# A change to a kernel

A Trainium2 kernel in raw Bass. Each change is traced through the code before it is run; then its result is given, and at the end why.

## The inputs

From the reference program:

~~~python
kernel_name = 'mk_rec_standalone_d1_rec_r8_b27c3e'
~~~

The reference program's inputs, by name, type and shape:

~~~text
r_x: float32 [2048, 256, 32]
r_y: float32 [2048, 256]
r_error0: float32 [2048]
r_gate0: float32 [2048, 8]
L0_rec_We: float32 [32, 24]
L0_rec_Ue: float32 [32, 24]
L0_rec_be: float32 [24]
L0_rec_Wx: float32 [8, 32, 32]
L0_rec_Ws: float32 [8, 32, 32]
L0_rec_bk: float32 [8, 32]
L0_rec_enc_w1: float32 [500, 64]
L0_rec_enc_b1: float32 [64]
L0_rec_enc_w2: float32 [64, 16]
L0_rec_enc_b2: float32 [16]
L0_rec_gate_w: float32 [16, 8]
L0_rec_gate_b: float32 [8]
L0_rec_lstm_wih1: float32 [16, 64]
L0_rec_lstm_whh1: float32 [16, 64]
L0_rec_lstm_b1: float32 [64]
L0_rec_lstm_wih2: float32 [16, 64]
L0_rec_lstm_whh2: float32 [16, 64]
L0_rec_lstm_b2: float32 [64]
~~~

## The kernel

This version passes the check below. Parts that the changes do not touch are left out, as marked.

~~~python
from contextlib import ExitStack
import numpy as np
import concourse.bass as bass
import concourse.mybir as mybir
from concourse.alu_op_type import AluOpType as ALU
FP32, FP16 = mybir.dt.float32, mybir.dt.float16
ACT = mybir.ActivationFunctionType
AX = mybir.AxisListType.X
BATCH, STEPS, D_IN = 2048, 256, 32
MEM, C, S, TRAJ, H, ENC = 20, 8, 32, 24, 16, 64
P = 128
GROUPS = 2
HF, Q = 2, 4
TILES = HF * Q
GB = TILES * P
COLS = HF * P
INP = TRAJ + 1
NS = C * S
PER_TILE = 5
HT = MEM // PER_TILE
HROWS = PER_TILE * INP
WINDOW = 10
LOOPS = (STEPS - 1) // PER_TILE
DEPTH = 3
TABLE = 2 * MEM + 3
PADDED = STEPS + PER_TILE - 1
ZR = Q * TRAJ
ER = Q * INP
Z_AT = COLS
HALF = P // 2
TENSOR_HEAD = 0
ENTRY_ROWS = (slice(0, HALF), slice(HALF, ER))
HIST_INC = 16 * Q
CAND_ORDER = (3, 0, 1, 2)
FIRST_HALF = (0, 0)
PIECES = ((0, 0), (1, 0), (0, 1))
assert 1 + LOOPS * PER_TILE == STEPS and HT * PER_TILE == MEM
def recurrent_kernel(nc, x_l, y_l, y, error0, gate0, w, ident_c, columns_c, ind_c, out):
    ctx = ExitStack()
    with ctx:
        def sb(name, shape, dt=FP32):
            return ctx.enter_context(nc.sbuf_tensor(name, shape, dt))
        def ps(name):
            return ctx.enter_context(nc.psum_tensor(name, [P, 512], FP32))
        def sem(name):
            return ctx.enter_context(nc.semaphore(name))
        ident = sb("ident", [P, P])
        columns = sb("columns", [P, 6])
        set_scale = [columns[:, c:c + 1] for c in range(2)]
        err_rows, be_col, enc1_bias, enc2_bias = (columns[:, c:c + 1] for c in range(2, 6))
        indicator = sb("indicator", [P, 512], FP16)
        ones16 = sb("ones16", [P, P], FP16)
        w_we = sb("w_we", [P, ER])
        w_ue = sb("w_ue", [P, ER])
# ... lines 55 to 61 left out
        w_enc2 = sb("w_enc2", [P, 2 * H])
        cell_w = [sb(f"cell_w{n}", [P, HF, 4, HALF]) for n in range(2)]
        gate_w = sb("gate_w", [P, HF, Q * C])
        bias_stage = sb("bias_stage", [4, 2, P])
        bias_low = sb("bias_low", [4, 2, P], FP16)
        cell_bias = sb("cell_bias", [P, 2, P], FP16)
        gate_bias_stage = sb("gate_bias_stage", [1, TILES * C])
        gate_bias_low = sb("gate_bias_low", [1, TILES * C], FP16)
        gate_bias = sb("gate_bias", [P, TILES * C], FP16)
# ... lines 71 to 83 left out
        cell_in = [sb(f"cell_in{n}", [P, GROUPS, HF, P]) for n in range(2)]
        gates = [sb(f"gates{n}", [P, GROUPS, 5, P]) for n in range(2)]
        added = [sb(f"added{n}", [P, GROUPS, 2, P]) for n in range(2)]
# ... lines 87 to 106 left out
        a_ps = [ps(f"a_ps{g}") for g in range(GROUPS)]
        chain = [ps(f"chain{g}") for g in range(GROUPS)]
        s_load, s_biases, s_table, s_zero, s_parts, s_fix, s_prep, s_ready = (
            sem(n) for n in ("s_load", "s_biases", "s_table", "s_zero", "s_parts", "s_fix", "s_prep", "s_ready"))
# ... lines 111 to 120 left out
        q_mulpool = [sem(f"q_mulpool{q}") for q in range(2)]
        q_cand = [sem(f"q_cand{q}") for q in range(Q)]
        q_mul = [sem(f"q_mul{pair}") for pair in range(2)]
        q_cps, q_gates, q_added, q_cell, q_tanhc, q_h = (
            [sem(f"q_{n}{c}") for c in range(2)]
            for n in ("cps", "gates", "added", "cell", "tanhc", "h"))
        (q_hnext, q_logps, q_peak, q_logit, q_exp, q_total, q_recip, q_share, q_fresh, q_gate,
         q_errsum, q_theta, q_onetheta, q_kept, q_pred, q_ring, q_predout) = (
            sem(f"q_{n}") for n in ("hnext", "logps", "peak", "logit", "exp", "total", "recip", "share",
                                    "fresh", "gate", "errsum", "theta", "onetheta", "kept", "pred",
                                    "ring", "predout"))
        q_out_gate = [sem(f"q_out_gate{c}") for c in range(2)]
# ... lines 133 to 135 left out
        def x_slot(u):
            return (1 + u) % PER_TILE
        def w_slot(u):
            return u % PER_TILE
        def run_phases(eng, phase, turn_start=None, head_slot=None):
            items = [None] * DEPTH
            for p in range(GROUPS):
                items = [(p, p + 1, -1)] + items[:DEPTH - 1]
                phase(items, None)
            with nc.Fori(0, LOOPS, engines=[eng.engine], hint_back_edge=True, head_slot=head_slot) as turn:
                base = eng.snap(turn * (GROUPS * PER_TILE))
                extra = turn_start(turn) if turn_start else None
                items = [(g, eng.snap(base + (g + 1)), -1) for g in reversed(range(GROUPS))]
                for u in range(PER_TILE):
                    for g in range(GROUPS):
                        n = eng.snap(base + (GROUPS * (u + 1) + g + 1))
                        items = [(g, n, u)] + items[:DEPTH - 1]
                        phase(items, extra)
            items = [(g, GROUPS * (STEPS - 1) + g + 1, -1) for g in reversed(range(GROUPS))]
            for p in range(DEPTH - 1):
                items = [None] + items[:DEPTH - 1]
                phase(items, "end")
        def load_by(eng):
            def load(dst, src):
                eng.dma_start(dst, src).then_inc(s_load, 16)
                loads[0] += 16
            return load
        loads = [0]
        low_rows, high_rows = slice(0, HALF), slice(HALF, P)
        CELL0_OUT = (low_rows, high_rows)
        CELL1_OUT = (high_rows, low_rows)
        AGENT_ROWS = (high_rows, low_rows)
        @block.sync
        def _(sp):
# ... lines 170 to 183 left out
                sp.dma_start(y_rows[ZR:ER, t, :, :].rearrange("p g b -> p (g b)"), y_l[Q * t:Q * t + Q, :])\
                    .then_inc(s_y[t], 16)
            sp.wait_ge(s_parts, 1)
            sp.dma_start(cell_bias[4:8, :, :], bias_low[0:4, :, :]).then_inc(s_fix, 16)
            sp.dma_start(gate_bias[1:2, :], gate_bias_low[0:1, :]).then_inc(s_fix, 16)
            sp.dma_start(cand_bias[1:P:D_IN, :], cand_bias_low[0:P:D_IN, :]).then_inc(s_fix, 16)
            def history_weights(slot, start):
                sp.dma_start(w_hist[:, slot, :, :, :],
                             enc1_table[:, bass.ds(start, HT, PER_TILE), :, :])\
                    .then_inc(s_wh[slot], 16)
            sp.wait_ge(s_ready, 1)
            history_weights(w_slot(-1), PER_TILE)
            history_weights(0, PER_TILE + 1)
            history_weights(1, PER_TILE + 2)
            def turn_start(turn):
                here = sp.snap((turn % HT) * BATCH)
                after = sp.snap(((turn + 1) % HT) * BATCH)
                table = sp.snap((turn % HT) * PER_TILE)
                ahead_x = sp.snap(turn * (PER_TILE * P))
                ahead_y = sp.snap(turn * (PER_TILE * Q))
                return here, after, table, ahead_x, ahead_y
# ... lines 205 to 245 left out
        @block.tensor
        def _(pe):
            pe.wait_ge(s_ready, 1)
            pe.wait_ge(s_fix, 16 * 3)
            def state_transpose(item, hf):
                g, n, u = item
                for pair in range(2):
                    pe.wait_ge(q_sum[hf][pair], n)
                last = nc.tensor.matmul(chain[g][:, P * hf:P * hf + P],
                                        state[:, g, hf, :, :].rearrange("p q s -> p (q s)"),
                                        ident[:, :], is_transpose=True, start=False, stop=True,
                                        skip_group_check=True)
                if hf == HF - 1:
                    last.then_inc(q_trps, 1)
            def x_wait(item, extra):
                g, n, u = item
                if g == 0:
                    pe.wait_ge(s_x[x_slot(u)], extra[0][u] if extra else 16)
            def encoded_x(item, extra):
                g, n, u = item
                x_wait(item, extra)
                pe.wait_ge(q_mul[1], n)
                for rows in ENTRY_ROWS:
                    nc.tensor.matmul(chain[g][rows, Z_AT:Z_AT + COLS], w_we[:, rows], x_sb[:, x_slot(u), g, :],
                                     start=True, stop=False, skip_group_check=True)
            def encoded_s(item):
                g, n, u = item
                pe.wait_ge(q_st, n)
                for rows in ENTRY_ROWS:
                    last = nc.tensor.matmul(chain[g][rows, Z_AT:Z_AT + COLS], w_ue[:, rows], state_t[:, g, :],
                                            start=False, stop=True, skip_group_check=True)
                last.then_inc(q_zps, 1)
            def quarter(t, q):
                return t[D_IN * q:D_IN * q + D_IN]
            def candidates_bias(item):
                g, n, u = item
                for q in CAND_ORDER:
                    pe.wait_ge(q_cand[q], n)
                for q in range(Q):
                    rows = slice(D_IN * q, D_IN * q + D_IN)
                    nc.tensor.matmul(cand_ps[q][:, :], ones16[rows, :], cand_bias[rows, :],
                                     start=True, stop=False, skip_group_check=True)
            def candidates_x(item):
                g, n, u = item
                for hf in range(HF):
                    for q in range(Q):
                        rows = slice(D_IN * q, D_IN * q + D_IN)
                        nc.tensor.matmul(cand_ps[q][:, NS * hf:NS * hf + NS],
                                         x_sb[rows, x_slot(u), g, P * hf:P * hf + P], w_x[rows, :],
                                         start=False, stop=False, skip_group_check=True)
# ... lines 296 to 304 left out
            def history_waits(item, extra):
                g, n, u = item
                if g == 0:
                    pe.wait_ge(s_wh[w_slot(u)], extra[1][u] if extra else 16)
                if extra:
                    pe.wait_ge(s_hist[g], extra[2][u])
            def history(item, kk, first=0, end=len(PIECES)):
                g, n, u = item
                k = HT - 1 - kk
                for t in range(first, end):
                    wp, xp = PIECES[t]
                    for half in range(2):
                        at = GB * g + 512 * half
                        nc.tensor.matmul(a_ps[g][ENC * half:ENC * half + ENC, :],
                                         w_hist[0:HROWS, w_slot(u), kk, wp, :],
                                         hist[0:HROWS, xp, k, at:at + 512],
                                         start=(kk == 0 and t == 0), stop=False, skip_group_check=True)
            def encoder1_now(item):
                g, n, u = item
                pe.wait_ge(q_err, n)
                pe.wait_ge(q_enc, n)
                for p in range(2):
                    for rows in CELL0_OUT:
                        last = nc.tensor.matmul(a_ps[g][rows, COLS * p:COLS * p + COLS], w_now[0:ER, p, rows],
                                                entry[0:ER, g, :], start=False, stop=True,
                                                skip_group_check=True)
                last.then_inc(q_aps, 1)
            def encoder2(item):
                g, n, u = item
                pe.wait_ge(q_a, n)
                for p in range(2):
                    for hf in range(HF):
                        at = AGENT_ROWS[hf].start + 2 * H * p
                        last = nc.tensor.matmul(a_ps[g][at:at + 2 * H, 0:P], w_enc2[:, :],
                                                a_sb[:, g, COLS * p + P * hf:COLS * p + P * hf + P],
                                                start=True, stop=True, skip_group_check=True)
                last.then_inc(q_inps, 1)
            def bias_of_cell(item, c):
                g, n, u = item
                if c == 0:
                    pe.wait_ge(q_enc, n)
                    pe.wait_ge(q_rl, n)
                else:
                    pe.wait_ge(q_out_gate[0], n)
                    pe.wait_ge(q_gates[0], n)
                for rows in CELL0_OUT:
                    nc.tensor.matmul(chain[g][rows, :], cell_bias[:, c, rows], indicator[:, :],
                                     start=True, stop=False, skip_group_check=True)
            def cell_gates(item, c):
                g, n, u = item
                if c == 0:
                    pe.wait_ge(q_in, n)
                    pe.wait_ge(q_in_high, n)
                    pe.wait_ge(q_hnext, n)
                else:
                    pe.wait_ge(q_h[0], n)
                for r in range(4):
                    for hf in range(HF):
                        rows = (CELL0_OUT, CELL1_OUT)[c][hf]
                        last = nc.tensor.matmul(chain[g][rows, P * r:P * r + P], cell_w[c][:, hf, r, :],
                                                cell_in[c][:, g, hf, :], start=False, stop=True,
                                                skip_group_check=True)
                last.then_inc(q_cps[c], 1)
            def logit_bias(item):
                g, n, u = item
                pe.wait_ge(q_out_gate[1], n)
                pe.wait_ge(q_gates[1], n)
                for rows in CELL0_OUT:
                    nc.tensor.matmul(chain[g][rows, 0:TILES * C], ones16[:, rows], gate_bias[:, :],
                                     start=True, stop=False, skip_group_check=True)
            def gate_logits(item):
                g, n, u = item
                pe.wait_ge(q_h[1], n)
                for hf in range(HF):
                    for rows in CELL0_OUT:
# ... lines 380 to 384 left out
            def turn_start(turn):
                x_count = [pe.snap(turn * 16 + 16)] * (PER_TILE - 1) + [pe.snap(turn * 16 + 32)]
                w_count = x_count
                entries = [pe.snap(turn * (HIST_INC * PER_TILE) + HIST_INC * (1 + u)) for u in range(PER_TILE)]
                return x_count, w_count, entries
            def phase(items, extra):
# ... lines 391 to 395 left out
                    history(cur, 2, 1, 3)
                    history(cur, 3, 0, 1)
                    encoded_s(cur)
                if new:
                    history_waits(new, extra)
                    history(new, 0, 0, 1)
                if cur:
                    history(cur, 3, 1, 2)
                if old:
                    logit_bias(old)
                if new:
                    history(new, 0, 1, 2)
                if old:
                    gate_logits(old)
                if cur:
                    history(cur, 3, 2, 3)
                    encoder1_now(cur)
                    bias_of_cell(cur, 0)
                if new:
                    history(new, 0, 2, 3)
                    history(new, 1, 0, 2)
# ... lines 417 to 425 left out
                if new:
                    encoded_x(new, extra)
                if cur:
                    bias_of_cell(cur, 1)
                    cell_gates(cur, 1)
            run_phases(pe, phase, turn_start, {pe.engine: TENSOR_HEAD})
        @block.scalar
        def _(act):
            load = load_by(act)
            act.dma_start(enc1_stage, w["encoder"]).then_inc(s_table, 16)
            act.dma_start(bias_stage[:, :, :].rearrange("r n b -> r (n b)"), w["biases"]).then_inc(s_biases, 16)
            act.dma_start(gate_bias_stage[:, :], w["gate_b"]).then_inc(s_biases, 16)
            for n in range(2):
                load(cell_w[n][:, :, :, :].rearrange("p h r b -> p (h r b)"), w[f"cell{n}"])
            load(w_now[:, :, :].rearrange("p a b -> p (a b)"), w["now"])
            load(w_enc2[:, :], w["enc2"])
            load(gate_w[:, :, :].rearrange("p h c -> p (h c)"), w["gate_w"])
            load(indicator[:, :], ind_c)
            load(gate[:, :, :, :], gate0.rearrange("(g j p) c -> p g j c", g=GROUPS, p=P))
            act.dma_start(ys[:, :, :], y.rearrange("(n p) t -> p n t", p=P)).then_inc(s_ys, 16)
            act.wait_ge(s_ready, 1)
            def state_take(item):
                g, n, u = item
                act.wait_ge(q_trps, n)
                nc.scalar.activation(state_t[:, g, :], chain[g][:, 0:COLS], ACT.Copy).then_inc(q_st, 1)
            def encoded(item):
                g, n, u = item
                act.wait_ge(q_zps, n)
                nc.scalar.activation(entry[0:ZR, g, :], chain[g][0:ZR, Z_AT:Z_AT + COLS], ACT.Tanh,
                                     bias=be_col[0:ZR, 0:1]).then_inc(q_enc, 1)
            def at_least_zero(item):
                g, n, u = item
                act.wait_ge(q_zps, n)
                nc.scalar.activation(clamped[ZR:ER, g, :], chain[g][ZR:ER, Z_AT:Z_AT + COLS], ACT.Relu)\
                    .then_inc(q_rl, 1)
            def entry_high(item):
                g, n, u = item
                act.wait_ge(q_err, n)
                act.wait_ge(q_enc, n)
                nc.scalar.activation(entry_parts[0:ER, g, 0, :], entry[0:ER, g, :], ACT.Copy)\
                    .then_inc(q_eh, 1)
            def encoder1(item):
                g, n, u = item
                act.wait_ge(q_aps, n)
                nc.scalar.activation(a_sb[:, g, :], a_ps[g][:, :], ACT.Relu, bias=enc1_bias[:, 0:1])\
                    .then_inc(q_a, 1)
            def agent_input(item, hf):
                g, n, u = item
                rows = AGENT_ROWS[hf]
                act.wait_ge(q_inps, n)
                nc.scalar.activation(cell_in[0][rows, g, hf, :], a_ps[g][rows, 0:P], ACT.Relu,
                                     bias=enc2_bias[rows, 0:1]).then_inc(q_in, 1)
            def candidates(item, q):
                g, n, u = item
                if q == CAND_ORDER[0]:
                    act.wait_ge(q_candps, n)
                if q // 2 == 1:
                    act.wait_ge(q_mul[1], n)
                else:
                    act.wait_ge(q_mulpool[q], n)
                ins = nc.scalar.activation(cand[:, g, q // 2, :, q % 2, :, :].rearrange("p h s c -> p h (s c)"),
                                           cand_ps[q][:, :].rearrange("p (h k) -> p h k", h=HF), ACT.Tanh)
                ins.then_inc(q_cand[q], 1)
            def cell_tanhs(item, c):
                g, n, u = item
                act.wait_ge(q_cps[c], n)
                nc.scalar.activation(gates[c][:, g, 1:4, :].rearrange("p r b -> p (r b)"), chain[g][:, P:4 * P],
                                     ACT.Tanh).then_inc(q_gates[c], 1)
            def cell_tanh_out(item, c):
                g, n, u = item
                nc.scalar.activation(gates[c][:, g, 0, :], chain[g][:, 0:P], ACT.Tanh).then_inc(q_out_gate[c], 1)
            def value_tanh(item, c):
                g, n, u = item
                act.wait_ge(q_cell[c], n)
                nc.scalar.activation(tanh_c[c][:, g, :], gates[c][:, g, 4, :], ACT.Tanh, scale=0.5)\
                    .then_inc(q_tanhc[c], 1)
            def next_hidden(item, hf):
                g, n, u = item
                rows = CELL0_OUT[hf]
                if hf == 0:
                    act.wait_ge(q_h[0], n)
                last = nc.scalar.activation(cell_in[0][rows, g, hf, :], cell_in[1][rows, g, hf, :], ACT.Copy)
                if hf == HF - 1:
                    last.then_inc(q_hnext, 1)
            def exponentials(item):
                g, n, u = item
                act.wait_ge(q_logit, n)
                nc.scalar.activation(expd[:, g, :, :], logit[:, g, :, :], ACT.Exp).then_inc(q_exp, 1)
            def phase(items, extra):
# ... lines 515 to 530 left out
                    exponentials(cur)
                if new:
                    encoder1(new)
                if cur:
                    next_hidden(cur, 0)
                if new:
                    agent_input(new, 0)
                    cell_tanhs(new, 0)
                if cur:
                    next_hidden(cur, 1)
                if new:
                    cell_tanh_out(new, 0)
                    value_tanh(new, 0)
                    candidates(new, 3)
            run_phases(act, phase)
        @block.vector
        def _(dve):
            V = nc.vector
            V.memset(err_ring[:, :, :], 0.5).then_inc(s_zero, 1)
            V.memset(ones[:, :], 1.0)
            V.memset(ones16[:, :], 1.0)
            V.memset(cell_bias[:, :, :], 0.0)
            V.memset(gate_bias[:, :], 0.0)
            V.memset(cell_in[0][:, :, :, :], 0.0).then_inc(q_hnext, GROUPS)
            V.memset(cell_in[1][:, :, :, :], 0.0)
            V.memset(entry[:, :, :], 0.0)
# ... lines 557 to 561 left out
                    V.memset(state[:, :, hf, 2 * pair:2 * pair + 2, :], 0.0).then_inc(q_sum[hf][pair], GROUPS)
            V.memset(share[:, :, :], 0.0).then_inc(s_prep, 1)
            dve.wait_ge(s_prep, 1)
            dve.wait_ge(s_biases, 16 * 3)
            steps = [1]
            def link(ins):
                steps[0] += 1
                ins.then_inc(s_prep, 1)
                dve.wait_ge(s_prep, steps[0])
            link(V.tensor_copy(cand_bias[:, :], bk_stage))
            link(V.tensor_tensor(cand_bias_low[:, :], bk_stage, cand_bias[:, :], ALU.subtract))
            rows = bias_stage[0:3, :, :]
            link(V.tensor_scalar(rows, rows, 0.5, None, ALU.mult))
            link(V.tensor_copy(cell_bias[0:4, :, :], bias_stage[0:4, :, :]))
            link(V.tensor_tensor(bias_low[0:4, :, :], bias_stage[0:4, :, :], cell_bias[0:4, :, :], ALU.subtract))
            link(V.tensor_copy(gate_bias[0:1, :], gate_bias_stage[0:1, :]))
            V.tensor_tensor(gate_bias_low[0:1, :], gate_bias_stage[0:1, :], gate_bias[0:1, :], ALU.subtract)\
                .then_inc(s_parts, 1)
# ... lines 580 to 583 left out
                link(V.tensor_tensor(enc1_table[:, start:start + m, 1, :], enc1_stage[:, 0:m, :],
                                     enc1_table[:, start:start + m, 0, :], ALU.subtract))
            dve.wait_ge(s_load, loads[0])
            for hf in range(HF):
                own = cell_w[0][:, hf, :, :]
                link(V.tensor_scalar(own[:, 0:3], own[:, 0:3], set_scale[hf], 0.5, ALU.mult, ALU.mult))
                link(V.tensor_scalar(own[:, 3:4], own[:, 3:4], set_scale[hf], None, ALU.mult))
# ... lines 591 to 605 left out
            def error_sum(item):
                g, n, u = item
                dve.wait_ge(q_ring, n)
                V.tensor_reduce(err_sum[:, g, :], err_ring[:, TILES * g:TILES * g + TILES, :], AX,
                                ALU.add, apply_absolute_value=True).then_inc(q_errsum, 1)
            def thetas(item):
                g, n, u = item
                dve.wait_ge(q_errsum, n)
                V.tensor_scalar(theta[:, g, :], err_sum[:, g, :], 2.5 / WINDOW, 1.0, ALU.mult, ALU.min)\
                    .then_inc(q_theta, 1)
            def error_rows_wait(item, extra):
                g, n, u = item
                if g == 0:
                    dve.wait_ge(s_y[x_slot(u)], extra[0][u] if u >= 0 else 16)
            def errors(item):
                g, n, u = item
                dve.wait_ge(q_rl, n)
                V.scalar_tensor_tensor(entry[ZR:ER, g, :], clamped[ZR:ER, g, :], 1.0,
                                       y_rows[ZR:ER, x_slot(u), g, :], ALU.min, ALU.subtract)\
                    .then_inc(q_err, 1)
            def cell_terms(item, c):
                g, n, u = item
                dve.wait_ge(q_gates[c], n)
                V.scalar_tensor_tensor(added[c][:, g, :, :], gates[c][:, g, 1:3, :], 1.0,
                                       gates[c][:, g, 3:5, :], ALU.add, ALU.mult).then_inc(q_added[c], 1)
            def cell_value(item, c):
                g, n, u = item
                dve.wait_ge(q_added[c], n)
                V.scalar_tensor_tensor(gates[c][:, g, 4, :], added[c][:, g, 1, :], 0.5,
                                       added[c][:, g, 0, :], ALU.mult, ALU.add).then_inc(q_cell[c], 1)
            def new_hidden(item, c, hf):
                g, n, u = item
                rows = (CELL0_OUT, CELL1_OUT)[c][hf]
                if hf == FIRST_HALF[c]:
                    dve.wait_ge(q_tanhc[c], n)
                    dve.wait_ge(q_out_gate[c], n)
                last = V.scalar_tensor_tensor(cell_in[1][rows, g, hf, :], gates[c][rows, g, 0, :], 1.0,
                                              tanh_c[c][rows, g, :], ALU.add, ALU.mult)
                if hf != FIRST_HALF[c]:
                    last.then_inc(q_h[c], 1)
            def agent_input(item, hf):
                g, n, u = item
                rows = AGENT_ROWS[hf]
                dve.wait_ge(q_inps, n)
                V.tensor_scalar(cell_in[0][rows, g, hf, :], a_ps[g][rows, 0:P], enc2_bias[rows, 0:1], 0.0,
                                ALU.add, ALU.max).then_inc(q_in_high, 1)
            def over_c(t, g):
                return t[:, g, :].rearrange("p (j o) -> p j o", o=1).to_broadcast([P, TILES, C])
            def gate_ps(g):
                return chain[g][:, TILES * C:2 * TILES * C].rearrange("p (j c) -> p j c", c=C)
            def logits_of(g):
                return chain[g][:, 0:TILES * C].rearrange("p (j c) -> p j c", c=C)
            def peaks(item):
                g, n, u = item
                dve.wait_ge(q_logps, n)
                V.tensor_reduce(peak[:, g, :], logits_of(g), AX, ALU.max).then_inc(q_peak, 1)
            def below_peak(item):
                g, n, u = item
                dve.wait_ge(q_peak, n)
                V.tensor_tensor(logit[:, g, :, :], logits_of(g), over_c(peak, g), ALU.subtract)\
                    .then_inc(q_logit, 1)
            def totals(item):
                g, n, u = item
                dve.wait_ge(q_exp, n)
                V.tensor_reduce(total[:, g, :], expd[:, g, :, :], AX, ALU.add).then_inc(q_total, 1)
            def reciprocals(item):
                g, n, u = item
                dve.wait_ge(q_total, n)
                V.reciprocal(recip[:, g, :], total[:, g, :]).then_inc(q_recip, 1)
            def shares(item):
                g, n, u = item
                dve.wait_ge(q_recip, n)
                V.tensor_tensor(share[:, g, :], recip[:, g, :], theta[:, g, :], ALU.mult).then_inc(q_share, 1)
            def fresh_gate(item):
                g, n, u = item
                dve.wait_ge(q_share, n)
                V.tensor_tensor(fresh[:, g, :, :], expd[:, g, :, :], over_c(share, g), ALU.mult)\
                    .then_inc(q_fresh, 1)
            def new_gate(item):
                g, n, u = item
                dve.wait_ge(q_fresh, n)
                dve.wait_ge(q_kept, n)
                V.tensor_tensor(gate_ps(g), fresh[:, g, :, :], kept[:, g, :, :], ALU.add)\
                    .then_inc(q_gate, 1)
# ... lines 690 to 723 left out
            def turn_start(turn):
                return [[dve.snap(turn * 16 + 16)] * (PER_TILE - 1) + [dve.snap(turn * 16 + 32)]]
# ... lines 726 to 768 left out
        def _(pool):
            G = nc.gpsimd
# ... lines 771 to 773 left out
            def kept_share(item):
                g, n, u = item
                pool.wait_ge(q_theta, n)
                G.tensor_tensor(one_theta[:, g, :], ones[:, :], theta[:, g, :], ALU.subtract)\
                    .then_inc(q_onetheta, 1)
            def kept_gate(item):
                g, n, u = item
                pool.wait_ge(q_onetheta, n)
                pool.wait_ge(q_keptfrom, n)
                G.tensor_tensor(kept[:, g, :, :], gate[:, g, :, :],
                                one_theta[:, g, :].rearrange("p (j o) -> p j o", o=1)
                                .to_broadcast([P, TILES, C]), ALU.mult).then_inc(q_kept, 1)
            def gate_in_sbuf(item):
                g, n, u = item
                pool.wait_ge(q_fresh, n)
                pool.wait_ge(q_kept, n)
                G.tensor_tensor(gate[:, g, :, :], fresh[:, g, :, :], kept[:, g, :, :], ALU.add)\
                    .then_inc(q_keptfrom, 1)
            def mix_quarter(item, q):
                g, n, u = item
                pool.wait_ge(q_keptfrom, n + GROUPS)
                pool.wait_ge(q_cand[q], n + 1)
                for hf in range(HF):
                    pool.wait_ge(q_sum[hf][0], n + (GROUPS - 1))
                over_s = gate[:, g, q:Q:2, :].rearrange("p h (o c) -> p h o c", o=1)\
                    .to_broadcast([P, HF, S, C])
                G.tensor_tensor(mixed[:, 0, :, q, :, :], cand[:, g, 0, :, q, :, :], over_s, ALU.mult)\
                    .then_inc(q_mulpool[q], 1)
            def entry_low(item):
                g, n, u = item
                pool.wait_ge(q_eh, n)
                G.tensor_tensor(entry_parts[:, g, 1, :], entry[:, g, :], entry_parts[:, g, 0, :],
                                ALU.subtract).then_inc(q_el, 1)
            def place(item, extra):
                g, n, u = item
                if extra is None:
                    return 0, 1
                if extra == "end":
                    return STEPS - 1, STEPS % WINDOW
                step, odd, even = extra
                after = u + 2
                return step + (u + 1), (odd + after if after < PER_TILE else even + (after - PER_TILE))
# ... lines 816 to 824 left out
            def keep_prediction(item, extra):
                g, n, u = item
                tiles = slice(TILES * g, TILES * g + TILES)
                step, ring = place(item, extra)
                pool.wait_ge(q_pred, n)
                pred = pred_now[:, g, :].rearrange("p (j o) -> p j o", o=1)
                G.tensor_copy(preds[:, tiles, bass.ds(step, 1)], pred).then_inc(q_predout, 1)
            def turn_start(turn):
                step = pool.snap(turn * PER_TILE)
                odd = pool.snap((turn % 2) * PER_TILE)
                even = pool.snap((turn + 1) % 2 * PER_TILE)
                return step, odd, even
            def phase(items, extra):
                new, cur, old = items
                if old:
                    kept_gate(old)
                    gate_in_sbuf(old)
                    mix_quarter(old, 1)
                    mix_quarter(old, 0)
                    keep_prediction(old, extra)
                if new:
                    entry_low(new)
                if cur:
# ... lines 848 to 851 left out
def weights_laid_out(inputs):
    def of(name):
        return np.asarray(inputs["L0_rec_" + name], np.float32)
    def zeros(*shape):
        return np.zeros(shape, np.float32)
    out = dict(we=zeros(P, ER), ue=zeros(P, ER), wx=zeros(P, NS), ws=zeros(P, NS), bk=zeros(P, HF, NS),
               encoder=zeros(P, MEM, ENC), now=zeros(P, 2, P), enc2=zeros(P, 2 * H), gate_w=zeros(P, HF, Q, C),
               cell0=zeros(P, HF, 4, HALF), cell1=zeros(P, HF, 4, HALF))
    columns = zeros(P, 6)
    row = np.arange(P)
    columns[:, 0] = np.where(row < HALF, 0.5, 1.0)
    columns[:, 1] = np.where(row < HALF, 1.0, 0.5)
    columns[:, 2] = np.where((row % INP == INP - 1) & (row < HROWS), 0.5, 0.0)
    ages = of("enc_w1").reshape(MEM, INP, ENC).transpose(1, 0, 2)
    for q in range(Q):
        rows = slice(D_IN * q, D_IN * q + D_IN)
        out["we"][rows, q:ZR:Q] = of("We")
        out["ue"][rows, q:ZR:Q] = of("Ue")
        out["ue"][S * q + S - 1, ZR + q] = 1.0
        out["wx"][rows] = of("Wx").transpose(1, 2, 0).reshape(D_IN, NS)
        out["ws"][rows] = of("Ws").transpose(1, 2, 0).reshape(S, NS)
        out["bk"][D_IN * q] = of("bk").transpose(1, 0).reshape(1, NS)
        out["now"][q:ER:Q, q % 2, ENC * (q // 2):ENC * (q // 2) + ENC] = ages[:, 0]
        columns[q:ZR:Q, 3] = of("be")
    for s in range(PER_TILE):
        rows = slice(INP * s, INP * s + INP)
        out["encoder"][rows, s + 1:] = ages[:, 1:MEM - s]
        out["encoder"][rows, :s] = ages[:, MEM - s:]
    for half in range(2):
        rows = slice(ENC * half, ENC * half + ENC)
        out["enc2"][rows, H * half:H * half + H] = of("enc_w2")
        columns[rows, 4] = of("enc_b1")
    columns[:, 5] = np.tile(of("enc_b2"), P // H)
    order = (3, 0, 1, 2)
    for hf in range(HF):
        for k in range(Q):
            at = slice(H * k, H * k + H)
            own = slice(HALF * hf + H * k, HALF * hf + H * k + H)
            other = slice(HALF * (1 - hf) + H * k, HALF * (1 - hf) + H * k + H)
            for n, (by_own, by_other) in enumerate((("lstm_whh1", "lstm_wih1"), ("lstm_wih2", "lstm_whh2"))):
                out[f"cell{n}"][own, hf, :, at] = of(by_own).reshape(H, 4, H)[:, order]
                out[f"cell{n}"][other, hf, :, at] = of(by_other).reshape(H, 4, H)[:, order]
            out["gate_w"][other, hf, 2 * (k % 2) + k // 2] = of("gate_w")
    biases = np.stack([of(f"lstm_b{n + 1}").reshape(4, H)[list(order)] for n in range(2)], 1)
    out["biases"] = np.tile(biases, (1, 1, TILES))
    out["gate_b"] = np.tile(of("gate_b"), TILES)[None]
    return {n: a.reshape(a.shape[0], -1) for n, a in out.items()}, columns
def kernel(**inputs):
    import concourse.bacc as bacc
    from concourse.bass_utils import run_bass_kernel_spmd
    nc = bacc.Bacc("TRN2", target_bir_lowering=False, num_devices=1)
    arrays = {}
    def give(name, a):
        a = np.ascontiguousarray(a)
        arrays["in_" + name] = a
        return nc.dram_tensor("in_" + name, a.shape, mybir.dt.from_np(a.dtype), kind="ExternalInput").ap()
    split = (GROUPS, 2, HF, Q // 2, P)
    x = np.zeros((PADDED, 2, Q // 2, D_IN, GROUPS, HF, P), np.float32)
    x[:STEPS] = np.transpose(np.asarray(inputs["r_x"]).reshape(split + (STEPS, D_IN)), (5, 1, 3, 6, 0, 2, 4))
    x_l = give("x_l", x.reshape(PADDED * P, GROUPS * COLS))
    before = np.zeros((PADDED, 2, Q // 2, GROUPS, HF, P), np.float32)
    before[0] = np.transpose(np.asarray(inputs["r_error0"]).reshape(split), (1, 3, 0, 2, 4))
    before[1:STEPS] = np.transpose(np.asarray(inputs["r_y"]).reshape(split + (STEPS,)), (5, 1, 3, 0, 2, 4))[:-1]
    y_l = give("y_l", before.reshape(PADDED * Q, GROUPS * COLS))
    y = give("y", inputs["r_y"])
    error0 = give("error0", inputs["r_error0"])
    gate0 = give("gate0", inputs["r_gate0"])
    laid_out, columns = weights_laid_out(inputs)
    w = {n: give(n, a) for n, a in laid_out.items()}
    indicator = np.zeros((P, 4, P), np.float16)
    for r in range(4):
        indicator[r, r] = indicator[4 + r, r] = 1.0
    ident_c = give("ident_c", np.eye(P, dtype=np.float32))
    columns_c = give("columns_c", columns)
    ind_c = give("ind_c", indicator.reshape(P, 512))
    out = nc.dram_tensor("preds_out", (BATCH, STEPS), FP32, kind="ExternalOutput").ap()
    recurrent_kernel(nc, x_l, y_l, y, error0, gate0, w, ident_c, columns_c, ind_c, out)
    result = run_bass_kernel_spmd(nc, [arrays], core_ids=[0])
    return result.results[0]["preds_out"]
~~~

## The check

Each version is built for the chip and then run in the instruction-level simulator with its race detector on. The run must end, and the outputs must be finite and agree with the reference within bounds. A version can fail by a data race, a semaphore race, a deadlock, NaN or inf, wrong values, a read of memory that it has not written, or a refusal by the build. The simulator fills memory that was never written with NaN and refuses most reads of bytes that still belong to an earlier tile.

## Change 1, to the kernel above

~~~diff
--- before.py
+++ after.py
@@ -33,9 +33,11 @@
 HIST_INC = 16 * Q
 CAND_ORDER = (3, 0, 1, 2)
 FIRST_HALF = (0, 0)
+OUT_GATE, IN_GATE, FORGET_GATE, NEW_GATE = range(4)
+IN_CHAIN, IN_A = (IN_GATE, FORGET_GATE), (NEW_GATE, OUT_GATE)
 PIECES = ((0, 0), (1, 0), (0, 1))
 assert 1 + LOOPS * PER_TILE == STEPS and HT * PER_TILE == MEM
-def recurrent_kernel(nc, x_l, y_l, y, error0, gate0, w, ident_c, columns_c, ind_c, out):
+def recurrent_kernel(nc, x_l, y_l, y, error0, gate0, w, ident_c, columns_c, out):
     ctx = ExitStack()
     with ctx:
         def sb(name, shape, dt=FP32):
@@ -45,10 +47,10 @@
         def sem(name):
             return ctx.enter_context(nc.semaphore(name))
         ident = sb("ident", [P, P])
-        columns = sb("columns", [P, 6])
+        columns = sb("columns", [P, 6 + 2 * 4])
         set_scale = [columns[:, c:c + 1] for c in range(2)]
         err_rows, be_col, enc1_bias, enc2_bias = (columns[:, c:c + 1] for c in range(2, 6))
-        indicator = sb("indicator", [P, 512], FP16)
+        cell_bias = [[columns[:, 6 + 4 * c + r:7 + 4 * c + r] for r in range(4)] for c in range(2)]
         ones16 = sb("ones16", [P, P], FP16)
         w_we = sb("w_we", [P, ER])
         w_ue = sb("w_ue", [P, ER])
@@ -62,9 +64,6 @@
         w_enc2 = sb("w_enc2", [P, 2 * H])
         cell_w = [sb(f"cell_w{n}", [P, HF, 4, HALF]) for n in range(2)]
         gate_w = sb("gate_w", [P, HF, Q * C])
-        bias_stage = sb("bias_stage", [4, 2, P])
-        bias_low = sb("bias_low", [4, 2, P], FP16)
-        cell_bias = sb("cell_bias", [P, 2, P], FP16)
         gate_bias_stage = sb("gate_bias_stage", [1, TILES * C])
         gate_bias_low = sb("gate_bias_low", [1, TILES * C], FP16)
         gate_bias = sb("gate_bias", [P, TILES * C], FP16)
@@ -121,9 +120,9 @@
         q_mulpool = [sem(f"q_mulpool{q}") for q in range(2)]
         q_cand = [sem(f"q_cand{q}") for q in range(Q)]
         q_mul = [sem(f"q_mul{pair}") for pair in range(2)]
-        q_cps, q_gates, q_added, q_cell, q_tanhc, q_h = (
+        q_cps_if, q_cps_go, q_gates, q_added, q_cell, q_tanhc, q_h = (
             [sem(f"q_{n}{c}") for c in range(2)]
-            for n in ("cps", "gates", "added", "cell", "tanhc", "h"))
+            for n in ("cps_if", "cps_go", "gates", "added", "cell", "tanhc", "h"))
         (q_hnext, q_logps, q_peak, q_logit, q_exp, q_total, q_recip, q_share, q_fresh, q_gate,
          q_errsum, q_theta, q_onetheta, q_kept, q_pred, q_ring, q_predout) = (
             sem(f"q_{n}") for n in ("hnext", "logps", "peak", "logit", "exp", "total", "recip", "share",
@@ -184,7 +183,6 @@
                 sp.dma_start(y_rows[ZR:ER, t, :, :].rearrange("p g b -> p (g b)"), y_l[Q * t:Q * t + Q, :])\
                     .then_inc(s_y[t], 16)
             sp.wait_ge(s_parts, 1)
-            sp.dma_start(cell_bias[4:8, :, :], bias_low[0:4, :, :]).then_inc(s_fix, 16)
             sp.dma_start(gate_bias[1:2, :], gate_bias_low[0:1, :]).then_inc(s_fix, 16)
             sp.dma_start(cand_bias[1:P:D_IN, :], cand_bias_low[0:P:D_IN, :]).then_inc(s_fix, 16)
             def history_weights(slot, start):
@@ -246,7 +244,7 @@
         @block.tensor
         def _(pe):
             pe.wait_ge(s_ready, 1)
-            pe.wait_ge(s_fix, 16 * 3)
+            pe.wait_ge(s_fix, 16 * 2)
             def state_transpose(item, hf):
                 g, n, u = item
                 for pair in range(2):
@@ -339,32 +337,26 @@
                                                 a_sb[:, g, COLS * p + P * hf:COLS * p + P * hf + P],
                                                 start=True, stop=True, skip_group_check=True)
                 last.then_inc(q_inps, 1)
-            def bias_of_cell(item, c):
-                g, n, u = item
-                if c == 0:
-                    pe.wait_ge(q_enc, n)
-                    pe.wait_ge(q_rl, n)
-                else:
-                    pe.wait_ge(q_out_gate[0], n)
-                    pe.wait_ge(q_gates[0], n)
-                for rows in CELL0_OUT:
-                    nc.tensor.matmul(chain[g][rows, :], cell_bias[:, c, rows], indicator[:, :],
-                                     start=True, stop=False, skip_group_check=True)
+            def gate_at(g, r):
+                bank, place = (chain[g], IN_CHAIN.index(r)) if r in IN_CHAIN else (a_ps[g], IN_A.index(r))
+                return bank[:, P * place:P * place + P]
             def cell_gates(item, c):
                 g, n, u = item
                 if c == 0:
                     pe.wait_ge(q_in, n)
                     pe.wait_ge(q_in_high, n)
-                    pe.wait_ge(q_hnext, n)
                 else:
                     pe.wait_ge(q_h[0], n)
-                for r in range(4):
+                for r in IN_CHAIN + IN_A:
                     for hf in range(HF):
                         rows = (CELL0_OUT, CELL1_OUT)[c][hf]
-                        last = nc.tensor.matmul(chain[g][rows, P * r:P * r + P], cell_w[c][:, hf, r, :],
-                                                cell_in[c][:, g, hf, :], start=False, stop=True,
+                        last = nc.tensor.matmul(gate_at(g, r)[rows, :], cell_w[c][:, hf, r, :],
+                                                cell_in[c][:, g, hf, :], start=True, stop=True,
                                                 skip_group_check=True)
-                last.then_inc(q_cps[c], 1)
+                    if r == IN_CHAIN[-1]:
+                        last.then_inc(q_cps_if[c], 1)
+                    if r == IN_A[-1]:
+                        last.then_inc(q_cps_go[c], 1)
             def logit_bias(item):
                 g, n, u = item
                 pe.wait_ge(q_out_gate[1], n)
@@ -396,13 +388,13 @@
                     history(cur, 2, 1, 3)
                     history(cur, 3, 0, 1)
                     encoded_s(cur)
+                if old:
+                    logit_bias(old)
                 if new:
                     history_waits(new, extra)
                     history(new, 0, 0, 1)
                 if cur:
                     history(cur, 3, 1, 2)
-                if old:
-                    logit_bias(old)
                 if new:
                     history(new, 0, 1, 2)
                 if old:
@@ -410,7 +402,6 @@
                 if cur:
                     history(cur, 3, 2, 3)
                     encoder1_now(cur)
-                    bias_of_cell(cur, 0)
                 if new:
                     history(new, 0, 2, 3)
                     history(new, 1, 0, 2)
@@ -426,21 +417,18 @@
                 if new:
                     encoded_x(new, extra)
                 if cur:
-                    bias_of_cell(cur, 1)
                     cell_gates(cur, 1)
             run_phases(pe, phase, turn_start, {pe.engine: TENSOR_HEAD})
         @block.scalar
         def _(act):
             load = load_by(act)
             act.dma_start(enc1_stage, w["encoder"]).then_inc(s_table, 16)
-            act.dma_start(bias_stage[:, :, :].rearrange("r n b -> r (n b)"), w["biases"]).then_inc(s_biases, 16)
             act.dma_start(gate_bias_stage[:, :], w["gate_b"]).then_inc(s_biases, 16)
             for n in range(2):
                 load(cell_w[n][:, :, :, :].rearrange("p h r b -> p (h r b)"), w[f"cell{n}"])
             load(w_now[:, :, :].rearrange("p a b -> p (a b)"), w["now"])
             load(w_enc2[:, :], w["enc2"])
             load(gate_w[:, :, :].rearrange("p h c -> p (h c)"), w["gate_w"])
-            load(indicator[:, :], ind_c)
             load(gate[:, :, :, :], gate0.rearrange("(g j p) c -> p g j c", g=GROUPS, p=P))
             act.dma_start(ys[:, :, :], y.rearrange("(n p) t -> p n t", p=P)).then_inc(s_ys, 16)
             act.wait_ge(s_ready, 1)
@@ -472,6 +460,7 @@
             def agent_input(item, hf):
                 g, n, u = item
                 rows = AGENT_ROWS[hf]
+                act.wait_ge(q_hnext, n)
                 act.wait_ge(q_inps, n)
                 nc.scalar.activation(cell_in[0][rows, g, hf, :], a_ps[g][rows, 0:P], ACT.Relu,
                                      bias=enc2_bias[rows, 0:1]).then_inc(q_in, 1)
@@ -488,25 +477,25 @@
                 ins.then_inc(q_cand[q], 1)
             def cell_tanhs(item, c):
                 g, n, u = item
-                act.wait_ge(q_cps[c], n)
-                nc.scalar.activation(gates[c][:, g, 1:4, :].rearrange("p r b -> p (r b)"), chain[g][:, P:4 * P],
-                                     ACT.Tanh).then_inc(q_gates[c], 1)
+                act.wait_ge(q_cps_if[c], n)
+                for place, r in enumerate(IN_CHAIN):
+                    at = chain[g][:, P * place:P * place + P]
+                    nc.scalar.activation(at if c == 0 else gates[c][:, g, r, :], at, ACT.Tanh,
+                                         bias=cell_bias[c][r][:, 0:1])
+                act.wait_ge(q_cps_go[c], n)
+                at = P * IN_A.index(NEW_GATE)
+                nc.scalar.activation(gates[c][:, g, NEW_GATE, :], a_ps[g][:, at:at + P], ACT.Tanh,
+                                     bias=cell_bias[c][NEW_GATE][:, 0:1]).then_inc(q_gates[c], 1)
             def cell_tanh_out(item, c):
                 g, n, u = item
-                nc.scalar.activation(gates[c][:, g, 0, :], chain[g][:, 0:P], ACT.Tanh).then_inc(q_out_gate[c], 1)
+                at = P * IN_A.index(OUT_GATE)
+                nc.scalar.activation(gates[c][:, g, OUT_GATE, :], a_ps[g][:, at:at + P], ACT.Tanh,
+                                     bias=cell_bias[c][OUT_GATE][:, 0:1]).then_inc(q_out_gate[c], 1)
             def value_tanh(item, c):
                 g, n, u = item
                 act.wait_ge(q_cell[c], n)
                 nc.scalar.activation(tanh_c[c][:, g, :], gates[c][:, g, 4, :], ACT.Tanh, scale=0.5)\
                     .then_inc(q_tanhc[c], 1)
-            def next_hidden(item, hf):
-                g, n, u = item
-                rows = CELL0_OUT[hf]
-                if hf == 0:
-                    act.wait_ge(q_h[0], n)
-                last = nc.scalar.activation(cell_in[0][rows, g, hf, :], cell_in[1][rows, g, hf, :], ACT.Copy)
-                if hf == HF - 1:
-                    last.then_inc(q_hnext, 1)
             def exponentials(item):
                 g, n, u = item
                 act.wait_ge(q_logit, n)
@@ -531,14 +520,8 @@
                     exponentials(cur)
                 if new:
                     encoder1(new)
-                if cur:
-                    next_hidden(cur, 0)
-                if new:
                     agent_input(new, 0)
                     cell_tanhs(new, 0)
-                if cur:
-                    next_hidden(cur, 1)
-                if new:
                     cell_tanh_out(new, 0)
                     value_tanh(new, 0)
                     candidates(new, 3)
@@ -549,7 +532,6 @@
             V.memset(err_ring[:, :, :], 0.5).then_inc(s_zero, 1)
             V.memset(ones[:, :], 1.0)
             V.memset(ones16[:, :], 1.0)
-            V.memset(cell_bias[:, :, :], 0.0)
             V.memset(gate_bias[:, :], 0.0)
             V.memset(cell_in[0][:, :, :, :], 0.0).then_inc(q_hnext, GROUPS)
             V.memset(cell_in[1][:, :, :, :], 0.0)
@@ -562,7 +544,7 @@
                     V.memset(state[:, :, hf, 2 * pair:2 * pair + 2, :], 0.0).then_inc(q_sum[hf][pair], GROUPS)
             V.memset(share[:, :, :], 0.0).then_inc(s_prep, 1)
             dve.wait_ge(s_prep, 1)
-            dve.wait_ge(s_biases, 16 * 3)
+            dve.wait_ge(s_biases, 16 * 2)
             steps = [1]
             def link(ins):
                 steps[0] += 1
@@ -570,10 +552,6 @@
                 dve.wait_ge(s_prep, steps[0])
             link(V.tensor_copy(cand_bias[:, :], bk_stage))
             link(V.tensor_tensor(cand_bias_low[:, :], bk_stage, cand_bias[:, :], ALU.subtract))
-            rows = bias_stage[0:3, :, :]
-            link(V.tensor_scalar(rows, rows, 0.5, None, ALU.mult))
-            link(V.tensor_copy(cell_bias[0:4, :, :], bias_stage[0:4, :, :]))
-            link(V.tensor_tensor(bias_low[0:4, :, :], bias_stage[0:4, :, :], cell_bias[0:4, :, :], ALU.subtract))
             link(V.tensor_copy(gate_bias[0:1, :], gate_bias_stage[0:1, :]))
             V.tensor_tensor(gate_bias_low[0:1, :], gate_bias_stage[0:1, :], gate_bias[0:1, :], ALU.subtract)\
                 .then_inc(s_parts, 1)
@@ -584,6 +562,9 @@
                 link(V.tensor_tensor(enc1_table[:, start:start + m, 1, :], enc1_stage[:, 0:m, :],
                                      enc1_table[:, start:start + m, 0, :], ALU.subtract))
             dve.wait_ge(s_load, loads[0])
+            for c in range(2):
+                halved = columns[:, 6 + 4 * c:6 + 4 * c + NEW_GATE]
+                link(V.tensor_scalar(halved, halved, 0.5, None, ALU.mult))
             for hf in range(HF):
                 own = cell_w[0][:, hf, :, :]
                 link(V.tensor_scalar(own[:, 0:3], own[:, 0:3], set_scale[hf], 0.5, ALU.mult, ALU.mult))
@@ -626,8 +607,13 @@
             def cell_terms(item, c):
                 g, n, u = item
                 dve.wait_ge(q_gates[c], n)
-                V.scalar_tensor_tensor(added[c][:, g, :, :], gates[c][:, g, 1:3, :], 1.0,
-                                       gates[c][:, g, 3:5, :], ALU.add, ALU.mult).then_inc(q_added[c], 1)
+                if c == 0:
+                    shares = chain[g][:, 0:2 * P].rearrange("p (r b) -> p r b", b=P)
+                else:
+                    shares = gates[c][:, g, 1:3, :]
+                V.scalar_tensor_tensor(added[c][:, g, :, :], shares, 1.0, gates[c][:, g, 3:5, :],
+                                       ALU.add, ALU.mult)\
+                    .then_inc(q_added[c], 1)
             def cell_value(item, c):
                 g, n, u = item
                 dve.wait_ge(q_added[c], n)
@@ -646,6 +632,7 @@
             def agent_input(item, hf):
                 g, n, u = item
                 rows = AGENT_ROWS[hf]
+                dve.wait_ge(q_hnext, n)
                 dve.wait_ge(q_inps, n)
                 V.tensor_scalar(cell_in[0][rows, g, hf, :], a_ps[g][rows, 0:P], enc2_bias[rows, 0:1], 0.0,
                                 ALU.add, ALU.max).then_inc(q_in_high, 1)
@@ -799,6 +786,11 @@
                     .to_broadcast([P, HF, S, C])
                 G.tensor_tensor(mixed[:, 0, :, q, :, :], cand[:, g, 0, :, q, :, :], over_s, ALU.mult)\
                     .then_inc(q_mulpool[q], 1)
+            def next_hidden(item):
+                g, n, u = item
+                pool.wait_ge(s_ready, 1)
+                pool.wait_ge(q_h[1], n)
+                G.tensor_copy(cell_in[0][:, g, :, :], cell_in[1][:, g, :, :]).then_inc(q_hnext, 1)
             def entry_low(item):
                 g, n, u = item
                 pool.wait_ge(q_eh, n)
@@ -841,6 +833,7 @@
                     gate_in_sbuf(old)
                     mix_quarter(old, 1)
                     mix_quarter(old, 0)
+                    next_hidden(old)
                     keep_prediction(old, extra)
                 if new:
                     entry_low(new)
@@ -857,7 +850,7 @@
     out = dict(we=zeros(P, ER), ue=zeros(P, ER), wx=zeros(P, NS), ws=zeros(P, NS), bk=zeros(P, HF, NS),
                encoder=zeros(P, MEM, ENC), now=zeros(P, 2, P), enc2=zeros(P, 2 * H), gate_w=zeros(P, HF, Q, C),
                cell0=zeros(P, HF, 4, HALF), cell1=zeros(P, HF, 4, HALF))
-    columns = zeros(P, 6)
+    columns = zeros(P, 6 + 2 * 4)
     row = np.arange(P)
     columns[:, 0] = np.where(row < HALF, 0.5, 1.0)
     columns[:, 1] = np.where(row < HALF, 1.0, 0.5)
@@ -892,8 +885,8 @@
                 out[f"cell{n}"][own, hf, :, at] = of(by_own).reshape(H, 4, H)[:, order]
                 out[f"cell{n}"][other, hf, :, at] = of(by_other).reshape(H, 4, H)[:, order]
             out["gate_w"][other, hf, 2 * (k % 2) + k // 2] = of("gate_w")
-    biases = np.stack([of(f"lstm_b{n + 1}").reshape(4, H)[list(order)] for n in range(2)], 1)
-    out["biases"] = np.tile(biases, (1, 1, TILES))
+    for n in range(2):
+        columns[:, 6 + 4 * n:10 + 4 * n] = np.tile(of(f"lstm_b{n + 1}").reshape(4, H)[list(order)].T, (TILES, 1))
     out["gate_b"] = np.tile(of("gate_b"), TILES)[None]
     return {n: a.reshape(a.shape[0], -1) for n, a in out.items()}, columns
 def kernel(**inputs):
@@ -918,13 +911,9 @@
     gate0 = give("gate0", inputs["r_gate0"])
     laid_out, columns = weights_laid_out(inputs)
     w = {n: give(n, a) for n, a in laid_out.items()}
-    indicator = np.zeros((P, 4, P), np.float16)
-    for r in range(4):
-        indicator[r, r] = indicator[4 + r, r] = 1.0
     ident_c = give("ident_c", np.eye(P, dtype=np.float32))
     columns_c = give("columns_c", columns)
-    ind_c = give("ind_c", indicator.reshape(P, 512))
     out = nc.dram_tensor("preds_out", (BATCH, STEPS), FP32, kind="ExternalOutput").ap()
-    recurrent_kernel(nc, x_l, y_l, y, error0, gate0, w, ident_c, columns_c, ind_c, out)
+    recurrent_kernel(nc, x_l, y_l, y, error0, gate0, w, ident_c, columns_c, out)
     result = run_bass_kernel_spmd(nc, [arrays], core_ids=[0])
     return result.results[0]["preds_out"]
~~~

### Trace

**Step 1. The hunks in order.**
- Constants: gate names 0 to 3, `IN_CHAIN = (1, 2)`, `IN_A = (3, 0)`. `ind_c` leaves the signature.
- SBUF: `columns` grows to 14 columns. `indicator`, `bias_stage`, `bias_low` and the old `cell_bias` tile go. `cell_bias` becomes a list of column slices.
- Semaphores: `q_cps` splits into `q_cps_if` and `q_cps_go`. `s_fix` drops to 2 DMAs and `s_biases` to 2.
- TensorE: `bias_of_cell` is removed. `cell_gates` writes two gates to `chain[g]` and two to `a_ps[g]` with `start=True`, without `q_hnext`. `logit_bias(old)` moves ahead of `history_waits(new)`.
- ScalarE: bias operands are added, the input and forget tanhs of cell 0 write `chain` in place, `agent_input` waits `q_hnext`, and `next_hidden` is removed.
- VectorE: the bias columns are halved, `cell_terms` reads `chain` for cell 0, and `agent_input` waits `q_hnext`.
- GpSimd: gains `next_hidden`, a full-tile copy.
- Host: biases go into `columns[:, 6:14]`.

**Step 2. Do setup counts still match?** `s_fix` keeps `gate_bias` and `cand_bias`: 2 × 16, matching `pe.wait_ge(s_fix, 16 * 2)`. `s_biases` loses one DMA and its wait loses 16; the third DMA is on an unprinted line. `loads[0]` is counted as the program is built, so dropping the indicator load adjusts itself. The load of `columns` is unprinted too; `columns_c` and the tile both become [128, 14].

**Step 3. Are the bias values right?** `of("lstm_b1").reshape(4, 16)[order].T` is (16, 4); tiled by 8 it is (128, 4), fitting columns 6:10, and 10:14 for n = 1. `halved` covers 6+4c to 6+4c+2, the gates OUT, IN and FORGET. The removed code halved rows 0:3 likewise and left row 3 whole. The halving follows `dve.wait_ge(s_load, loads[0])`, and each is linked through `s_prep`. Rows repeat every 16, and both row halves are multiples of 16, so the column serves either cell's row placement. ACTIVATE computes `func(scale * in + bias)`, so the old sum is reproduced.

**Step 4. Removed waits of `bias_of_cell(cur, 0)`: `q_enc`, `q_rl`.** Could PE overwrite `chain[g]` while ScalarE reads z? `cell_gates(·, 0)` waits `q_in`, which follows `q_inps`, `q_a`, `q_aps`, and so `encoder1_now`, which waits `q_err` and `q_enc`. `errors` waits `q_rl` before raising `q_err`. Both orders survive. The state in columns 0:256 was read before `q_st`, which `encoded_s` waits.

**Step 5. The two banks inside one cell.** PE writes `chain[g]` 0:256, then raises `q_cps_if`, then writes `a_ps[g]` 0:256 and raises `q_cps_go`. ScalarE meanwhile touches only `chain[g]` until `act.wait_ge(q_cps_go[c], n)`. VectorE reads `chain[g]` after `q_gates[0]`, raised by a later ScalarE instruction; ScalarE's queue is strict FIFO and its later accesses for that cell are to `a_ps[g]`. No pair shares a bank there.
The earlier readers of `a_ps[g]` are `encoder1` and both `agent_input` halves, and `q_in` with `q_in_high` cover them.

**Step 6. Does `start=True` eight times spoil data?** It clears written bits across the bank and quadrants, but the Trainium skill's PSUM page says only the bits are cleared, not the data. Each half of a gate is one complete K=128 matmul, so nothing needs accumulating afterwards. Is any sum open in those banks? In `a_ps[g]`, `encoder1_now(cur)` has closed the history sum and `encoder2` has ended; in `chain[g]`, z is consumed. The other item's open history is in `a_ps[1-g]`.

**Step 7. Cell 1 over cell 0.** The removed waits were `q_out_gate[0]` and `q_gates[0]`. `cell_gates(·, 1)` waits `q_h[0]`. `new_hidden(0)` waits `q_out_gate[0]` and `q_tanhc[0]`; the latter follows `q_cell`, `q_added` and the VectorE read of `chain`. Both banks are free by then.

**Step 8. Next history over cell 1's `a_ps` gates.** In the first loop phase the new item is (g0, n=3), cur (g1, 2), old (g0, 1). `cell_gates` of item 1 wrote `a_ps[0]` in the previous phase. `logit_bias(old)` now runs first and waits `q_out_gate[1] >= 1` and `q_gates[1] >= 1`; only then does `history(new, 0, 0, 1)` start. Middle trips keep n and n−2 paired in the same way. The two prologue phases have no old and no earlier cell in that group; the tail has no new. The move is what closes this hazard.

**Step 9. Can the move deadlock?** The instructions jumped over are `history_waits` and history matmuls, which raise no semaphore. `logit_bias` waits for tanhs whose matmuls were issued a phase earlier. `encoded_s(cur)` still precedes it. Part of ScalarE's phase is unprinted, but no producer was moved behind the wait.

**Step 10. `next_hidden` on GpSimd: counts.** The memset gives `q_hnext` 2, so items 1 and 2 proceed. Item 3 needs 3, raised by item 1's copy; item 2·256 needs the copy of item 510. GpSimd waits `s_ready` before its first increment, so VectorE's +2 comes first and no wait has two possible suppliers.

**Step 11. Its bytes.** The copy covers all rows, so it also puts cell 1's hidden state in the agent rows of `cell_in[0]`. `agent_input` overwrites those: (hf 0, high) on ScalarE, visible in its phase, and the other half on VectorE, counted by `q_in_high`. Both now wait `q_hnext >= n`. The rows kept, hf 0 low and hf 1 high, are exactly `CELL0_OUT`. `q_h[1] >= n` implies the cell 0 hidden writes and the PE reads of `cell_in[0]`. The next write of `cell_in[1]`, `new_hidden(n+2, 0)`, follows `cell_gates(n+2, 0)`, hence `q_in` and the copy. PE's dropped `q_hnext` wait is covered by the same chain.

**Step 12. Can that wait hang?** The state used by item n+2 already depends on GpSimd's `mix_quarter(n)`, through `q_sum`. `next_hidden(n)` follows directly, and its extra wait `q_h[1] >= n` precedes the logits that produced `q_fresh(n)`. `keep_prediction(n)` comes after it. No new cycle appears in the printed order.

**Step 13. Operand legality.** GpSimd touches only SBUF. `cell_terms` has one PSUM tensor, `chain`, and one from SBUF. In-place ScalarE writes to PSUM are fp32. The view `shares` orders IN then FORGET against `gates[0][3:5]`, NEW then cell value, as before. `gates[0]` slots 1:3 are no longer read. SBUF use falls.

**Step 14. Weighing.** No fault was found. The riskiest access is the gate data in `a_ps[g]` against the next history, closed by the moved `logit_bias(old)` waits; next is the full copy, closed by `q_hnext` in both `agent_input` functions. The residue of doubt is in unprinted phase lines and any leftover use of a removed name there. The version is expected to pass.

Verdict before the run: it passes the check (chance of passing: 87 in 100).

### Result

The version passed the check. It also gave the right result on a Trainium2 chip.

## Why change 1 passed

A near version failed with a data race:

~~~text
RaceCondition: Serialization hazard (Pool instruction with Q7 core 4 reading SBUF partitions 64-79 then Pool instruction with Q7 core 0 reading SBUF partitions 64-79): the earlier instruction is Pool instruction #7 and engine Pool is only synchronized with Pool instructions through #5 when the current instruction issues; two Q7 cores both reading, or both writing, the same 16 SBUF partitions at the same time can corrupt data and hang the Pool engine (seen on trn2 hardware). Make the Pool engine wait for the earlier instruction's completion before it issues the current one.
Earlier instruction:
[cut]
~~~

From that version to this one:

~~~diff
--- before.py
+++ after.py
@@ -346,5 +346,4 @@
                     pe.wait_ge(q_in, n)
                     pe.wait_ge(q_in_high, n)
-                    pe.wait_ge(q_hnext, n)
                 else:
                     pe.wait_ge(q_h[0], n)
@@ -462,4 +461,5 @@
                 g, n, u = item
                 rows = AGENT_ROWS[hf]
+                act.wait_ge(q_hnext, n)
                 act.wait_ge(q_inps, n)
                 nc.scalar.activation(cell_in[0][rows, g, hf, :], a_ps[g][rows, 0:P], ACT.Relu,
@@ -633,4 +633,5 @@
                 g, n, u = item
                 rows = AGENT_ROWS[hf]
+                dve.wait_ge(q_hnext, n)
                 dve.wait_ge(q_inps, n)
                 V.tensor_scalar(cell_in[0][rows, g, hf, :], a_ps[g][rows, 0:P], enc2_bias[rows, 0:1], 0.0,
@@ -788,8 +789,7 @@
             def next_hidden(item):
                 g, n, u = item
-                pool.wait_ge(q_h[0], n)
-                for hf, rows in enumerate(CELL0_OUT):
-                    last = G.tensor_copy(cell_in[0][rows, g, hf, :], cell_in[1][rows, g, hf, :])
-                last.then_inc(q_hnext, 1)
+                pool.wait_ge(s_ready, 1)
+                pool.wait_ge(q_h[1], n)
+                G.tensor_copy(cell_in[0][:, g, :, :], cell_in[1][:, g, :, :]).then_inc(q_hnext, 1)
             def entry_low(item):
                 g, n, u = item
@@ -834,7 +834,5 @@
                     mix_quarter(old, 1)
                     mix_quarter(old, 0)
-                if cur:
-                    next_hidden(cur)
-                if old:
+                    next_hidden(old)
                     keep_prediction(old, extra)
                 if new:
~~~

The easiest place to break was the hidden-state copy moved to GpSimd. The near version copied it in two Pool instructions per item: `G.tensor_copy(cell_in[0][rows, g, hf, :], cell_in[1][rows, g, hf, :])` over `CELL0_OUT`, one from partition 0 and one from partition 64. The message reports core 4 and then core 0 reading partitions 64-79. The Q7 cores are counted from the operand's start partition: in an instruction whose operand starts at 64, partitions 64-79 are read by core 0, whereas in one starting at 0 they are read by core 4, and nothing made Pool wait for the earlier one. Likely the pair is a 128-partition Pool instruction (#7) followed by the half copy starting at 64; the message names no code lines.

The passing version issues one copy, `G.tensor_copy(cell_in[0][:, g, :, :], cell_in[1][:, g, :, :])`, so both operands start at partition 0, as do the other printed Pool operands, and each 16-partition block belongs to the same core in all of them.

Copying every row also writes the agent rows. With it came `q_hnext` waits in both `agent_input` functions, so their writes land after the copy, and `pool.wait_ge(q_h[1], n)` places the copy after cell 1's writes of `cell_in[1]`. Pool's `q_hnext` increments come after `s_ready`.

The trace in hindsight. The forecast was right. Steps 10 and 11 decided it for the copy's counts and bytes, and step 8 for the `a_ps` reuse. The trace never asked which Q7 cores serve the Pool copy: step 13 checked only that "GpSimd touches only SBUF", leaving the near version's hazard unexamined, though the all-rows slice closes it. Step 2 rested on left-out lines (the third biases DMA, the load of `columns`), step 9 on ScalarE's partly unprinted phase, and step 10 on the unseen source of `s_ready`. The pass settles, in the simulator, the doubts about these set-up counts and about leftover names; the chip run also gave the right result.

To carry over. When work moves to GpSimd, check the start partition of each Pool operand against the earlier Pool instructions not known complete: a different start gives the same partitions to another core, and where both instructions read them, or both write them, a completion wait or an explicit drain is needed between the two. When a copy is widened to all rows, check every writer of the added rows.
